# A change to a kernel

A Trainium2 kernel in raw Bass. Each change is traced through the code before it is run; then its result is given, and at the end why.

## The inputs

From the reference program:

~~~python
kernel_name = 'mk_metaformer_d2_conv_nchw128_r4_ab1854'
~~~

The reference program's inputs, by name, type and shape:

~~~text
x: float32 [2, 32, 64, 64]
L0_conv_e0b0c1: float32 [32, 32, 3, 3]
L0_conv_e0b0c2: float32 [32, 32, 3, 3]
L0_conv_e0b1c1: float32 [32, 32, 3, 3]
L0_conv_e0b1c2: float32 [32, 32, 3, 3]
L0_conv_e1b0c1: float32 [32, 32, 3, 3]
L0_conv_e1b0c2: float32 [32, 32, 3, 3]
L0_conv_e1b0ds: float32 [32, 32, 1, 1]
L0_conv_e1b1c1: float32 [32, 32, 3, 3]
L0_conv_e1b1c2: float32 [32, 32, 3, 3]
L0_conv_e2b0c1: float32 [32, 32, 3, 3]
L0_conv_e2b0c2: float32 [32, 32, 3, 3]
L0_conv_e2b0ds: float32 [32, 32, 1, 1]
L0_conv_e2b1c1: float32 [32, 32, 3, 3]
L0_conv_e2b1c2: float32 [32, 32, 3, 3]
L0_conv_dec0w: float32 [32, 32, 2, 2]
L0_conv_dec1w: float32 [32, 32, 2, 2]
L0_ffn_gate_w: float32 [16, 32]
L0_ffn_gate_b: float32 [16]
L0_ffn_weight1: float32 [16, 33, 128]
L0_ffn_weight2: float32 [16, 129, 32]
L1_conv_Wv: float32 [32, 32]
L1_conv_bv: float32 [32]
L1_conv_Wom: float32 [32, 108]
L1_conv_bom: float32 [108]
L1_conv_Wo: float32 [32, 32]
L1_conv_gamma: float32 [32]
L1_conv_beta: float32 [32]
L1_conv_Wc: float32 [32, 32]
L1_ffn_gate_w: float32 [16, 32]
L1_ffn_gate_b: float32 [16]
L1_ffn_weight1: float32 [16, 33, 128]
L1_ffn_weight2: float32 [16, 129, 32]
~~~

## The kernel

This version passes the check below. Parts that the changes do not touch are left out, as marked.

~~~python
import itertools
from contextlib import ExitStack
import numpy as np
import concourse.bass as bass
from concourse import mybir
F32 = mybir.dt.float32
I32 = mybir.dt.int32
ALU = mybir.AluOpType
ACT = mybir.ActivationFunctionType
AX_X = mybir.AxisListType.X
NI, C, HW = 2, 32, 64
R = 4
# ... lines 13 to 18 stand in the diff
LOW = -3.0e38
FAR = 1.0e30
G, K, CG = 4, 9, 8
SHIFT0 = -65
NSHIFT = 130
SPAN = 8
MAX_SPANS = (NSHIFT + SPAN - 1) // SPAN
MAX_PAIRS = NSHIFT // 2 + 1
MIN_TURNS = 2
NWORD = MAX_PAIRS * G * MAX_SPANS
MAX_TURNS = MAX_PAIRS * MAX_SPANS // 2 + 2
# ... lines 30 to 32 left out
TAPS = K * HW
# ... lines 34 to 37 left out
PROW = PY * CG
PLANE = PX * PROW
# ... lines 40 to 58 left out
CONST, NCONST = columns(
    ("ident", 128), ("chan_mean", 128), ("chan_mean4", 4), ("eps6", 1), ("eps5", 1), ("row_mean", 128), ("same_expert", 128), ("to_expert", 32),
    ("from_expert", 128), ("quarter", 4), ("parity", 2), ("rowsel", 4), ("colsel", 4), ("half", 4),
    ("stack", 64), ("ones", 128), ("steps", 2 * NSTEPS), ("shift", NSHIFT + 14), ("unit", 2), ("span", MAX_SPANS), ("odd", MAX_SPANS), ("bit", K),
# ... lines 63 to 65 left out
def constants():
# ... lines 67 to 97 left out
    put("odd", np.tile(512 * (np.arange(MAX_SPANS) % 2), (128, 1)))
# ... lines 99 to 115 left out
def metaformer_kernel(nc, x, convw, gate_w, gate_b, w1, w2, w2b, wcat, wo, gamma, beta,
                      wct, consts, tap_table, bias_rows, out):
    with ExitStack() as ctx:
        def sb(name, shape, dt=F32):
            return ctx.enter_context(nc.sbuf_tensor(name, shape, dt))
        def sem(name):
            return ctx.enter_context(nc.semaphore(name))
        planes = nc.dram_tensor("planes", [NI * G * PLANE], F32, kind="Internal").ap()
        X = sb("X", [128, COLS])
# ... lines 125 to 138 left out
        def area(at, n):
            return arena[:, at:at + n]
# ... lines 141 to 160 left out
        U = area(23296, COLS)
# ... lines 162 to 186 left out
        ROW = SLOTS * HW
# ... lines 188 to 193 left out
        PAIR = 2 * SLOTS * HW
        ax_flat = area(19200, 2 * PAIR)
        hys = [area(8960 + at, THIRD + HY) for at in (HW, 0)]
        axs = [area(19200 + at, 4 * SLOTS * HW).rearrange("p (b j t) -> p b j t", b=2, j=2) for at in (HW, 0)]
        SHT = U
        T2 = area(25344, COLS)
        VAL = area(27392, COLS)
        Zt = area(29440, COLS)
        Pt = area(36472, 2048).rearrange("p (i h t) -> p i h t", i=2, h=2)
# ... lines 203 to 209 stand in the diff
        reach = area(45068, 2 * G * MAX_SPANS * K).rearrange("p (h g i k) -> p h g i k", h=2, g=G, k=K)
        unit_taps = area(46292, G * MAX_SPANS)
        unit_rows = area(46360, 4 * G * MAX_SPANS).rearrange("p (h t) -> p h t", h=4)
        spread_in = area(43246, 144)[0:72, :].rearrange("p (h j) -> p h j", h=2)
        step_cmp = area(43390, 2 * NSTEPS)[0:72, :].rearrange("p (h s) -> p h s", h=2)
        extreme = area(43650, 2)
        box = area(43652, 144).rearrange("p (h a k) -> p h a k", h=2, k=K)
        base, top = area(43796, 8), area(43804, 8)
# ... lines 218 to 237 left out
        psA = ctx.enter_context(nc.psum_tensor("psA", [128, COLS], F32))
# ... lines 239 to 248 left out
        ln_std, ln_rstd, ln_out = sem("ln_std"), sem("ln_rstd"), sem("ln_out")
# ... lines 250 to 253 left out
        x_upd = sem("x_upd")
        f_gw, f_xt, f_xts, f_lg, f_lgs = sem("f_gw"), sem("f_xt"), sem("f_xts"), sem("f_lg"), sem("f_lgs")
        f_top, f_ex, f_cand, f_ct, f_pack = sem("f_top"), sem("f_ex"), sem("f_cand"), sem("f_ct"), sem("f_pack")
        f_back, f_msk, f_max, f_rest = sem("f_back"), sem("f_msk"), sem("f_max"), sem("f_rest")
        f_exp, f_chosen, f_cexp, f_den, f_rden, f_p = (sem("f_exp"), sem("f_chosen"), sem("f_cexp"), sem("f_den"),
                                                       sem("f_rden"), sem("f_p"))
        f_pt, f_pts, f_pool, f_own, f_sum, f_rep = (sem("f_pt"), sem("f_pts"), sem("f_pool"), sem("f_own"),
                                                    sem("f_sum"), sem("f_rep"))
        f_spread, f_bd, f_h, f_hb, f_ht = sem("f_spread"), sem("f_bd"), sem("f_h"), sem("f_hb"), sem("f_ht")
# ... lines 263 to 269 stand in the diff
        pads_zero, z_bank = sem("pads_zero"), sem("z_bank")
        hat_abs, hat_y, hy_ready, ax_ready, first_hats, own_shifts = (
            sem("hat_abs"), sem("hat_y"), sem("hy_ready"), sem("ax_ready"), sem("first_hats"), sem("own_shifts"))
        v_loaded = [sem("v_loaded0"), sem("v_loaded1")]
        p_ready, w_sum, m_ready, acc_sum, pe_turn = (sem("p_ready"), sem("w_sum"),
                                                               sem("m_ready"), sem("acc_sum"), sem("pe_turn"))
        act_turn, dve_turn, sp_turn = sem("act_turn"), sem("dve_turn"), sem("sp_turn")
        listed, d_bounds = sem("listed"), sem("d_bounds")
        hat_b, mask_done, third_zero = sem("hat_b"), sem("mask_done"), sem("third_zero")
        rows_begun, pool_turn = sem("rows_begun"), sem("pool_turn")
        d_smp, d_turn, d_val, d_wo, d_st, d_agg, d_mean, d_dev, d_varm = (
            sem("d_smp"), sem("d_turn"), sem("d_val"), sem("d_wo"), sem("d_st"), sem("d_agg"), sem("d_mean"), sem("d_dev"),
            sem("d_varm"))
        d_std, d_sc, d_bn, d_zs, d_wc = sem("d_std"), sem("d_sc"), sem("d_bn"), sem("d_zs"), sem("d_wc")
# ... lines 284 to 295 left out
        CONVS = [("e0b0c1", A[0], A[1], None, None, 64), ("e0b0c2", A[1], A[2], A[0], None, 64),
# ... lines 297 to 302 left out
        for i, cv in enumerate(CONVS):
# ... lines 304 to 311 left out
            return bank(psA, j % NQ)[:, 0:ny * size].rearrange("p (y x) -> p y x", x=size)
        T3 = Tw.rearrange("p (h v k m) -> p h v k m", h=2, v=len(S1), k=3)
        S3 = Sw.rearrange("p (h v k m) -> p h v k m", h=2, v=2, k=3)
        E3 = Ew.rearrange("p (v m) -> p v m", v=2)
        D3 = Dw.rearrange("p (v h l m) -> p v h l m", v=2, h=2, l=2)
        raw3 = raw[:, 0:RAW3].rearrange("p (v k e o) -> p v k e o", v=12, k=3, e=3)
        raw_ds = raw[:, RAW3:RAW3 + 64].rearrange("p (v o) -> p v o", v=2)
        raw_up = raw[:, RAW3 + 64:RAWN].rearrange("p (v l m) -> p v l m", v=2, l=2)
        W_ALL = 5 * 2 + 2 + 2 + 2 * R
# ... lines 321 to 327 stand in the diff
        def w_bank(b):
            return psA[:, 1024 * b:1024 * b + 1024].rearrange("p (n s y) -> p n s y", n=NI, s=SPAN)
        def acc_bank(g):
            return ln_bank(g)[:, 0:BANK]
        def offsets(axis, g):
            return OM[:, (axis * G + g) * K:(axis * G + g + 1) * K, :].rearrange("p k y -> p (k y)")
        def hold(eng, value, lo, hi, reg=None, at_least=None, at_most=None):
            reg = reg or eng.alloc_register(f"held{next(held)}")
            if at_most is None and at_least is None:
                eng.reg_mov(reg, value)
                return eng.snap(reg, min_val=lo, max_val=hi)
            raw_value = scratch_of(eng)
            eng.reg_mov(raw_value, value)
            if at_most is not None:
                eng.reg_alu(reg if at_least is None else raw_value, eng.snap(raw_value), at_most, op=ALU.min)
            if at_least is not None:
                eng.reg_alu(reg, eng.snap(raw_value), at_least, op=ALU.max)
            return eng.snap(reg, min_val=lo, max_val=hi)
# ... lines 346 to 357 left out
        def group_start(eng, g):
            found = []
            for i in (0, 2):
                reg = eng.alloc_register(f"start{next(held)}")
                eng.reg_load(reg, ranges[0:1, 4 * g + i:4 * g + i + 1])
                found.append(eng.snap(reg, min_val=0, max_val=TOP_SHIFT))
            return found
        def group_counts(eng, g, rows=False):
            reg = eng.alloc_register(f"counts{next(held)}")
            eng.reg_load(reg, counts[0:1, g:g + 1])
            both = eng.snap(reg, min_val=4 * MIN_TURNS + 4096 * SPAN, max_val=4095 + 4096 * (NSHIFT + SPAN))
            turns, chunks = hold(eng, (both & 4095) >> 2, MIN_TURNS, MAX_TURNS), hold(eng, both >> 15, 1, MAX_SPANS)
            return (turns, chunks) if not rows else (turns, chunks, hold(eng, (both >> 12) - (2 * SPAN - 2), 0, NSHIFT + SPAN))
        def rows_behind(eng, g, ic, yrows):
            return hold(eng, yrows - ic * SPAN, 2, SPAN, reg=None, at_least=2, at_most=SPAN)
        def first_rows(g):
            return g % 2 * HY
        def rows_of_chunk(eng, g, ic, regs, name):
            return hold(eng, (ic & 1) * (THIRD - first_rows(g)) + first_rows(g), 0, THIRD, reg=regs[name])
        def load(eng, reg, table, at):
            eng.reg_load(reg, table[0:1, bass.ds(at, 1)])
            return eng.snap(reg, min_val=0, max_val=(1 << 31) - 1)
        def unit_word(eng, regs, at, name="word"):
            return load(eng, regs[name], words, at)
        def row_pairs(eng, word, reg):
            return hold(eng, word >> 16 & 15, 1, SPAN // 2, reg=reg)
        def tap_pairs(eng, word, reg):
            return hold(eng, word >> 12 & 15, 1, 5, reg=reg)
        UNIT = G * MAX_SPANS
        def jump_of(eng, regs, word):
            j = hold(eng, word >> 23, 0, 255, reg=regs["jump"])
            return j, hold(eng, j, 0, 1, reg=regs["has"], at_most=1)
# ... lines 390 to 393 left out
        def unit_at(eng, regs, name):
            return hold(eng, eng.snap(regs[name]), 0, NWORD - 1, reg=regs["index"], at_most=NWORD - 1)
        def units_of_chunk(eng, regs, g, ic, nc, taken=0):
            n = hold(eng, load(eng, regs["count"], unit_count, ic + g * MAX_SPANS) - taken, 1, MAX_PAIRS, reg=regs["count"])
            last = hold(eng, (ic + 1 < nc) * -1 + 1, 0, 1, reg=regs["last"])
            return hold(eng, n + last * (eng.snap(regs["left"]) - n), 1, 2 * MAX_TURNS, reg=regs["count"], at_least=1)
# ... lines 400 to 402 left out
                    .then_inc(ffn_in, 16)
            sp.dma_start(own, consts[:, NCST:]).then_inc(ffn_in, 16)
            for n in range(NI):
                sp.dma_start(W1b[16 * n:16 * n + 16], w1[f, :, C, :]).then_inc(ffn_in, 16)
            sp.dma_start(W2s, w2[f, :, 0:HID].rearrange("e h o -> h e o")).then_inc(ffn_in, 16)
            sp.dma_start(W2b, w2b[f]).then_inc(ffn_in, 16)
            sp.dma_start(gb, bass.AP(gate_b.tensor, f * EXP, [[0, 8], [1, EXP], [1, 1]])).then_inc(ffn_in, 16)
            for r in range(R):
                sp.dma_start(graw[32 * r:32 * r + 32, :], gate_w[f]).then_inc(ffn_in, 16)
# ... lines 412 to 418 stand in the diff
                for b in range(2):
                    sp.wait_ge(v_loaded[b], hold(sp, sp.snap(regs["units"]) * 16, 0, 1 << 20))
                    sp.sem_inc(sp_turn, 1)
            for n in range(NI):
                dst = bass.AP(planes.tensor, n * G * PLANE - SHIFT0 * PROW - SHIFT0 * CG,
                              [[PROW, HW], [PLANE, G], [1, HW * CG]])
                sp.dma_start(dst, VAL4[64 * n:64 * n + 64].rearrange("p g y c -> p g (y c)")).then_inc(d_vst, 16)
            sp.wait_ge(d_vst, 32 * (l + 1))
            sp.wait_ge(d_rng, l + 1)
            def load_rows(b, g, x, y):
                for j in range(2):
                    src = bass.AP(planes.tensor, g * PLANE + x * PROW + y * CG + j * PROW,
                                  [[PROW, HW], [G * PLANE, NI], [1, VN]])
                    sp.dma_start(Vt[64 * j:64 * j + 64, b], src).then_inc(v_loaded[b], 16)
            def weighed(b):
                count = row_pairs(sp, sp.snap(regs[f"word{b}"], min_val=0, max_val=(1 << 31) - 1), regs["rows"])
# ... lines 435 to 445 left out
            for g in range(G):
# ... lines 447 to 453 left out
                for b in range(2):
                    unit_word(sp, regs, g * MAX_SPANS + UNIT * b, f"word{b}")
                with sp.Fori(1, m):
                    for b in range(2):
                        weighed(b)
                        j, has = jump_of(sp, regs, sp.snap(regs[f"word{1 - b}"], min_val=0, max_val=(1 << 31) - 1))
# ... lines 460 to 462 left out
                        unit_word(sp, regs, unit_at(sp, regs, "at"), f"word{b}")
                        load_rows(b, g, hold(sp, sp.snap(regs["x"]), 0, TOP_SHIFT + 6, reg=regs["x_at"], at_most=TOP_SHIFT + 6),
                                  hold(sp, sp.snap(regs["y"]), 0, TOP_SHIFT, reg=regs["y_at"], at_most=TOP_SHIFT))
# ... lines 466 to 470 left out
        def load_image(eng, n):
            for r in range(R):
                src = bass.AP(x.tensor, n * C * HW * HW + r * HW, [[HW * HW, C], [R * HW, NY], [1, HW]])
                eng.dma_start(X[32 * r:32 * r + 32, n * 1024:(n + 1) * 1024].rearrange("p (y x) -> p y x", x=HW), src)\
                    .then_inc(x_in[n], 16)
        def store(eng, quadrants):
            for q in range(NQ):
                eng.wait_ge(x_upd, 3 * NQ + q + 1)
                n, half = divmod(q, 2)
                for r in quadrants:
                    dst = bass.AP(out.tensor, n * C * HW * HW + half * 8 * R * HW + r * HW,
                                  [[HW * HW, C], [R * HW, 8], [1, HW]])
                    eng.dma_start(dst, bank(X, q)[32 * r:32 * r + 32, :].rearrange("p (y x) -> p y x", x=HW))\
                        .then_inc(stored, 16)
        @block.sync
        def _(sp):
# ... lines 487 to 503 left out
            sp.wait_ge(hy_ready, hold(sp, sp.snap(regs["spans"]) + 1, 1, 1 << 12, at_least=1))
# ... lines 505 to 508 left out
        def dcn_pool(pool, l, regs):
            planes_of = OM.rearrange("p j y -> p (j y)")
            if l == 0:
                pool.wait_ge(ln_out, 3 * NQ)
# ... lines 513 to 525 left out
            for g in range(G):
                m, nc_, yrows = counted[g]
                if g < G - 1:
                    counted.append(group_counts(pool, g + 1, rows=True))
                    if g > 0:
                        pool.wait_ge(rows_begun, hold(pool, pool.snap(regs["units"]) + (-1), 1, 1 << 20, reg=regs["turns"], at_least=1))
                        pool.sem_inc(pool_turn, 1)
                    list_units(g + 1, counted[g + 1][0])
                def mask(ng):
                    return planes_of[:, (ng + 2 * G) * TAPS:(ng + 2 * G + 1) * TAPS].rearrange("p (s t) -> p s t", s=1)
                pool.reg_mov(regs["left"], m * 2)
                if g < G - 1:
# ... lines 538 to 544 stand in the diff
                            pool.wait_ge(hat_y, 2 * ((G - 1) * l + g) + 1 + k // 2)
                        for s in range(2 * k, 2 * k + 2):
                            at = first_rows(g + 1) + s * ROW
                            h = hy[:, at:at + ROW].rearrange("p (s t) -> p s t", s=1)[:, :, HW:HW + TAPS]
                            pool.tensor_tensor(h, h, mask(g + 1), ALU.mult).then_inc(mask_done, 1)
                    pool.reg_add(regs["masks"], regs["masks"], SPAN)
                with pool.Fori(0, nc_) as ic:
                    rows = rows_behind(pool, g, ic, yrows)
                    to = rows_of_chunk(pool, g, ic + 1, regs, "to")
                    pool.reg_mov(regs["at"], to)
                    n = units_of_chunk(pool, regs, g, ic, nc_)
                    pool.wait_ge(rows_begun, hold(pool, pool.snap(regs["units"]) + (1 < n), 1, 1 << 20, reg=regs["turns"], at_least=1))
# ... lines 557 to 571 left out
        def _(pool):
            regs = registers(pool, "index", "word", "jump", "has", "count", "last", "left", "units", "masks", "hats", "to", "at", "turns")
# ... lines 574 to 582 left out
            def scaled_copy(dst, src, by):
                if made[0]:
                    pool.wait_ge(w_ready, made[0])
                pool.tensor_scalar(dst, src, by, None, ALU.mult).then_inc(w_ready, 1)
# ... lines 587 to 619 left out
        def banded_act(act):
            act.wait_ge(w_zero, 1)
            act.wait_ge(raw_in, 16 * R)
            for one in BANDS[0]:
                dst, src = band(0, *one)
                act.activation(dst, src, ACT.Copy, scale=BN_S).then_inc(t_ready, 1)
        def banded_dve(dve):
            dve.wait_ge(w_zero, 1)
            dve.wait_ge(raw_in, 16 * R)
            for one in BANDS[1]:
                dst, src = band(1, *one)
                dve.tensor_scalar(dst, src, BN_S, None, ALU.mult).then_inc(t_ready, 1)
        def ln_bank(q):
            return [psW[:, 0], psW[:, 1], T0, T1][q]
        def ln_pe(pe, i, src, ready):
            for q in range(NQ):
                ready(pe, q)
                pe.matmul(bank(psA, q), const("chan_mean"), bank(src, q), start=True, stop=True)\
# ... lines 638 to 657 left out
        def ln_dve(dve, i, src, ready, dst, after=None, beside=None):
            for q in range(NQ):
                ready(dve, q)
                dve.wait_ge(ln_mean, NQ * i + q + 1)
                dve.tensor_tensor(bank(XCt, q), bank(src, q), bank(psA, q), ALU.subtract).then_inc(ln_cent, 1)
# ... lines 663 to 671 left out
            for q in range(NQ):
                dve.wait_ge(ln_wide, NQ * i + q + 1)
                dve.tensor_tensor(dst(q), rows_of(XCt, q), rows_of(psA, q), ALU.mult).then_inc(ln_out, 1)
# ... lines 675 to 681 left out
        def unet_pe(pe):
# ... lines 683 to 689 left out
            for j, (i, n, y0, ny) in enumerate(CHUNKS):
                name, src, _, res, ds_src, size = CONVS[i]
# ... lines 692 to 700 left out
                if name in S1:
                    v = S1.index(name)
                    for k in range(3):
                        mm = pair(ps, (T3[:, 0, v, k, :], T3[:, 1, v, k, :]), windows(src, n, y0, ny, 1, k),
# ... lines 705 to 713 left out
                else:
                    pe.wait_ge(w_ready, W_ALL)
                    v = S2.index(name)
                    for b in range(2):
                        for k in range(3):
                            w = S3[:, b, v, k, :]
                            x = [windows(src, n, 2 * y0 + h, ny, 2, k, size)[b] for h in range(2)]
# ... lines 721 to 745 left out
        def unet_act(act):
            for q in range(NQ):
# ... lines 748 to 750 left out
                act.wait_ge(ln_out, q + 1)
                act.activation(A[0][0][TOP, n, y0:y0 + 8, 1:65], u[TOP], ACT.Copy).then_inc(x0_top, 1)
                act.activation(A[0][0][LAST, n, y0 + 1:y0 + 9, 1:65], u[LAST], ACT.Copy).then_inc(x0_top, 1)
                act.activation(A[0][1][0:32, n, y0:y0 + 8, 1:65], u[0:32], ACT.Copy).then_inc(x0_top, 1)
            for j, (i, n, y0, ny) in enumerate(CHUNKS):
# ... lines 756 to 760 left out
        def x0_below(dve):
            def after(q):
# ... lines 763 to 765 left out
                for qq in (q - 1, q):
                    y0 = 8 * (qq % 2)
                    u = bank(U, qq).rearrange("p (y x) -> p y x", x=HW)
                    dve.wait_ge(ln_out, qq + 1)
# ... lines 770 to 772 left out
        def unet_dve(dve):
            for j, (i, n, y0, ny) in enumerate(CHUNKS):
# ... lines 775 to 790 left out
                if 6 <= i <= 7:
                    q = 2 * (i - 6) + n
                    m, y = q // 2, q % 2 * 8
                    dst = bank(X, q).rearrange("p (y x) -> p y x", x=HW)
                    for rows, dy in ((TOP, 0), (LAST, 1)):
                        dve.scalar_tensor_tensor(out=dst[rows], in0=A[0][0][rows, m, y + dy:y + dy + 8, 1:65], scalar=BN_S,
                                                 in1=dst[rows], op0=ALU.mult, op1=ALU.add).then_inc(f0_added, 1)
# ... lines 798 to 829 left out
        def ffn_pe(pe, f):
# ... lines 831 to 836 left out
            for pr in range(NQ):
                pe.wait_ge(ln_out, NQ * (1 if f == 0 else 3) + pr + 1)
# ... lines 839 to 906 left out
        def ffn_act(act, f):
            if f == 0:
                act.wait_ge(planes_zero, 16)
            for q in range(NQ):
                act.wait_ge(f_xt, NQ * f + q + 1)
                act.activation(XTs[:, 4 * q:4 * q + 4, :].rearrange("p j m -> p (j m)"), ln_bank(q)[:, 0:BANK], ACT.Copy)\
# ... lines 913 to 918 left out
            for b in range(2):
                act.wait_ge(f_pt, 2 * f + b + 1)
                act.activation(PTs[:, 4 * b:4 * b + 4, :].rearrange("p j m -> p (j m)"), psW[:, b, :], ACT.Copy)\
# ... lines 922 to 1013 left out
        def value_rows(i):
            y0, ny = OM_GROUPS[i]
            ps = psB if i % 2 == 0 else psA
            return (VAL4_rows[:, R * y0:R * (y0 + ny)].rearrange("p (t r) g c -> p t r g c", r=R),
                    ps[:, :].rearrange("p (r w) -> p r w", r=R)[:, :, 0:140 * ny].rearrange("p r (t j) -> p t r j", j=140)[:, :, :, 108:140].rearrange("p t r (g c) -> p t r g c", g=G))
        def om_rows(i):
            y0, ny = OM_GROUPS[i]
            return slice(R * y0, R * (y0 + ny))
        def dcn_pe(pe, l, regs):
            src = U if l == 0 else T2
# ... lines 1024 to 1037 stand in the diff
                              biases[rows, 0:ny, :].rearrange("p t j -> p (t j)"), start=True, stop=False,
                              skip_group_check=True, tile_position=(32 * r, 0))
                for t in range(ny):
                    for r in range(R):
                        rows = slice(32 * r, 32 * r + 32)
                        mm = pe.matmul(om_bank(i, r)[:, 140 * t:140 * t + 140], src[rows, 2 * HW * (y0 + t):2 * HW * (y0 + t + 1)], Wcat[rows, :],
                                       start=False, stop=t == ny - 1, skip_group_check=True, tile_position=(32 * r, 0))
                mm.then_inc(d_om, 1)
            pe.wait_ge(d_seen, 2 * (l + 1))
# ... lines 1047 to 1068 left out
            def sums(b, behind=None):
                word = pe.snap(regs["word"], min_val=0, max_val=(1 << 31) - 1)
                row_pairs(pe, word, regs[f"rows{b}"])
                pairs = tap_pairs(pe, word, regs["pairs"])
# ... lines 1073 to 1076 left out
                if behind is None:
                    j, has = jump_of(pe, regs, word)
# ... lines 1079 to 1082 left out
                with pe.Fori(0, pairs):
                    for part, (i, h0, h1) in enumerate(TAP_PARTS):
# ... lines 1085 to 1095 left out
            def accumulate(g, b):
                with pe.Fori(0, pe.snap(regs[f"rows{b}"], min_val=1, max_val=SPAN // 2)):
                    for part, (i, h0, h1) in enumerate(ROW_PARTS):
# ... lines 1099 to 1114 left out
                    accumulate(g, 1)
                sums(1, (g + 1) * MAX_SPANS if g < G - 1 else 0)
                accumulate(g, 0)
                if g < G - 1:
                    sums(0)
                accumulate(g, 1)
            pe.wait_ge(d_smp, NQ * (l + 1))
            for b in range(NY):
                mm = pe.transpose(psA[:, 128 * b:128 * b + 128], SMP[:, 128 * b:128 * b + 128], ident)
# ... lines 1124 to 1130 stand in the diff
            pe.wait_ge(d_dev, 3 * l + 3)
            pe.matmul(T1[:, 0:1], const("row_mean"), small[:, 10:11], start=True, stop=True).then_inc(d_varm, 1)
            for n in range(12):
                rest(psW[:, 0])
            if l == 1:
                for q in range(NQ):
                    pe.wait_ge(d_zs, q + 1)
                    pe.matmul(bank(psA, q), Wc_bd[:, :], bank(Zt, q), start=True, stop=True).then_inc(d_wc, 1)
        def val_out(k):
            return (VAL.rearrange("p (n b x) -> p b n x", n=NI, b=NY)[:, 4 * k:4 * k + 4],
                    bank(psA, k).rearrange("p (b n x) -> p b n x", b=4, n=NI))
        def smp_out(g):
            return (SMP.rearrange("p (y g c) -> p g y c", g=G, c=CG)[:, g],
                    acc_bank(g).rearrange("p (y c) -> p y c", c=CG))
        def dcn_act(act, l, regs):
            if l > 0:
                act.wait_ge(hy_ready, hold(act, act.snap(regs["spans"]) + 1, 1, 1 << 12))
            for i in range(NOM):
# ... lines 1149 to 1154 stand in the diff
            def own_at(at):
                return lambda i: own_shift[:, at + i:at + i + 1]
            def hats(dst, src, column, done, due=None):
                n = dst.shape[1]
                for i in range(n):
                    act.activation(dst[:, i], src, ACT.Abs, bias=column(i)).then_inc(hat_abs, 1)
                act.reg_add(regs["abses"], regs["abses"], n)
                act.wait_ge(hat_abs, act.snap(regs["abses"]))
                act.sem_inc(act_turn, 1)
# ... lines 1164 to 1166 left out
                act.activation(dst, dst, ACT.Relu, bias=1.0, scale=-1.0).then_inc(done, 1)
            def pair_hats(b, g, column):
                hats(ax[:, b, :, HW:HW + TAPS], planes_of[:, g * TAPS:g * TAPS + TAPS], column, ax_ready)
            def unit_hats(g, column, due):
                pair = act.snap(regs["pair"], min_val=0, max_val=PAIR)
                dst = ax_flat[:, bass.ds(pair, PAIR)].rearrange("p (j t) -> p j t", j=2)[:, :, HW:HW + TAPS]
                hats(dst, planes_of[:, bass.ds(g * TAPS, TAPS)], column, ax_ready, due)
                act.reg_mov(regs["pair"], act.snap(regs["pair"]) * -1 + PAIR)
            def row_hats(to, g, column, s0, n, done):
                dst = hy[:, to + s0 * ROW:to + (s0 + n) * ROW].rearrange("p (s t) -> p s t", s=n)
                hats(dst[:, :, HW:HW + TAPS], planes_of[:, bass.ds(g * TAPS + G * TAPS, TAPS)], column, done)
            def row_behind(g, s):
                at = act.snap(regs["row_at"], min_val=0, max_val=THIRD + HY - ROW)
                dst = hy[:, bass.ds(at, ROW)].rearrange("p (s t) -> p s t", s=1)[:, :, HW:HW + TAPS]
                y = hold(act, act.snap(regs["y"]) + s, 0, TOP_SHIFT + SPAN, reg=regs["next_y"], at_most=TOP_SHIFT + SPAN)
                act.activation(dst[:, 0], planes_of[:, (g + G) * TAPS:(g + G + 1) * TAPS], ACT.Abs, bias=shift_at(y)(0)).then_inc(hat_abs, 1)
# ... lines 1183 to 1185 left out
                act.activation(dst, dst, ACT.Relu, bias=1.0, scale=-1.0).then_inc(hat_b, 1)
                act.reg_add(regs["row_at"], regs["row_at"], ROW)
            def multiplied():
                word = act.snap(regs["word"], min_val=0, max_val=(1 << 31) - 1)
                act.reg_add(regs["steps"], regs["steps"], row_pairs(act, word, regs["rows"]) * ROW_LEAD)
                act.reg_add(regs["taps"], regs["taps"], tap_pairs(act, word, regs["rows"]) * TAP_LEAD)
# ... lines 1192 to 1196 left out
            act.wait_ge(d_act, OM_ACT * (l + 1))
# ... lines 1198 to 1205 left out
            for g in range(G):
# ... lines 1207 to 1211 left out
                if g == 0:
                    act.wait_ge(listed, hold(act, act.snap(regs["units"]), 1, 1 << 20, at_least=1))
# ... lines 1214 to 1218 left out
                unit_word(act, regs, g * MAX_SPANS + UNIT, "coming")
                def unit_step():
                    multiplied()
                    coming = act.snap(regs["coming"], min_val=0, max_val=(1 << 31) - 1)
                    j, has = jump_of(act, regs, coming)
                    act.reg_mov(regs["at"], index_behind(act.snap(regs["at"]), j, has))
                    act.reg_mov(regs["x"], shift_behind(act.snap(regs["x"]), j, has))
                    act.reg_mov(regs["word"], coming)
                    unit_word(act, regs, unit_at(act, regs, "at"), "coming")
                    act.reg_add(regs["left"], regs["left"], -1)
                    left = act.snap(regs["left"], min_val=0, max_val=2 * MAX_TURNS)
                    done = hold(act, left < 2, 0, 1, reg=regs["done"])
                    act.reg_mov(regs["due"], act.snap(regs["due"]) + has + done * (left - has))
                    due = hold(act, act.snap(regs["due"]), 0, 1 << 12, reg=regs["due_at"], at_least=0)
                    x = act.snap(regs["x"])
                    at = hold(act, x + done * (nx + 2 - left * 2 - x), 0, TOP_SHIFT + 6, reg=regs["x_at"], at_most=TOP_SHIFT + 6)
                    unit_hats(hold(act, done + g, g, g + 1, reg=regs["next_g"]) if after else g, shift_at(at), due)
                unit_step()
                if g > 0:
                    act.wait_ge(hy_ready, hold(act, act.snap(regs["spans"]) + 1, 1, 1 << 12))
# ... lines 1239 to 1252 left out
            act.wait_ge(hy_ready, hold(act, act.snap(regs["spans"]) + 1, 1, 1 << 12))
            act.sem_inc(act_turn, 1)
            act.wait_ge(acc_sum, act.snap(regs["steps"]) + ROW_LEAD)
            for g in range(1, G, 2):
                dst, src = smp_out(g)
                act.activation(dst, src, ACT.Copy).then_inc(d_smp, 1)
            act.wait_ge(words_read, l + 1)
            for k in range(1, NQ, 2):
                act.wait_ge(d_turn, NQ * l + k + 1)
                dst, src = val_out(k)
                act.activation(dst, src, ACT.Copy).then_inc(d_val, 1)
            act.wait_ge(d_varm, l + 1)
# ... lines 1265 to 1271 stand in the diff
                else:
                    act.activation(bank(Zt, q), bank(psA, q), ACT.Identity, bias=small[:, 14:15],
                                   scale=small[:, 13:14]).then_inc(d_bn, 1)
        def dcn_dve(dve, l, regs):
            if l == 0:
                dve.wait_ge(small_in, 16 * (4 * R + 3))
                rs = const("rowsel")
                for w, i in ((Wo_bd, 0), (Wc_bd, 1)):
# ... lines 1280 to 1285 left out
                dve.wait_ge(ln_out, 3 * NQ)
                dve.memset(hy_pad, 0.0).then_inc(pads_zero, 1)
                dve.memset(ax_pad, 0.0).then_inc(pads_zero, 1)
                dve.memset(zero_bank, 0.0).then_inc(z_bank, 1)
                dve.memset(jump, 0).then_inc(pads_zero, 1)
                dve.sem_inc(hy_ready, 1)
            else:
                dve.wait_ge(hy_ready, hold(dve, dve.snap(regs["chunks"]) + 1, 1, 1 << 12, at_least=1))
                dve.sem_inc(dve_turn, 1)
                dve.wait_ge(ax_ready, dve.snap(regs["hats"]))
                dve.sem_inc(dve_turn, 1)
                for b in range(2):
# ... lines 1298 to 1306 stand in the diff
            def step(ins):
                ins.then_inc(d_cmp, 1)
                own[0] += 1
            def settle():
                dve.wait_ge(d_cmp, OWN_STEPS * l + own[0])
            dve.wait_ge(d_bounds, OM_BOUNDS * (l + 1))
            for h, op in enumerate((ALU.min, ALU.max)):
                dve.tensor_reduce(seen[:, 72 * h:72 * h + 72], seen_part[:, h].rearrange("p i j -> p j i"), AX_X, op).then_inc(d_seen, 1)
            dve.wait_ge(d_tr, l + 1)
            for h, op in enumerate((ALU.min, ALU.max)):
# ... lines 1317 to 1337 left out
            for h, v in enumerate((base, top)):
# ... lines 1339 to 1349 left out
            for h, v in enumerate((-200.0, 1.0)):
# ... lines 1351 to 1364 left out
            for h, v in enumerate((-200.0, 1.0)):
# ... lines 1366 to 1385 left out
            first, last, height, count = [unit_rows[:, h] for h in range(4)]
            step(dve.tensor_scalar(first, first, 200.0, 0.0, ALU.add, ALU.max))
# ... lines 1388 to 1390 left out
            step(dve.tensor_scalar(first, first, float(SPAN - 1), None, ALU.min))
            step(dve.scalar_tensor_tensor(out=hull[:, 1], in0=hull[:, 1], scalar=-1.0, in1=hull[:, 0], op0=ALU.add, op1=ALU.max))
            settle()
            step(dve.tensor_tensor(height, last, first, ALU.subtract))
# ... lines 1395 to 1399 left out
            step(dve.tensor_tensor(unit_taps.rearrange("p (g i) -> p g i", g=G), unit_taps.rearrange("p (g i) -> p g i", g=G),
                                   const("odd").rearrange("p (g i) -> p g i", g=1).broadcast_to([128, G, MAX_SPANS]), ALU.add))
# ... lines 1402 to 1404 left out
            step(dve.tensor_scalar(hull_unit, hull_unit, 1, None, ALU.logical_shift_right))
# ... lines 1406 to 1419 left out
            step(dve.tensor_tensor(first, first, last, ALU.min))
# ... lines 1421 to 1423 left out
            step(dve.scalar_tensor_tensor(out=unit_words, in0=first, scalar=1048576.0, in1=unit_taps, op0=ALU.mult, op1=ALU.add))
# ... lines 1425 to 1427 left out
                dve.wait_ge(pads_zero, 3)
            settle()
            step(dve.scalar_tensor_tensor(out=counts[:, :], in0=total[0:1], scalar=2.0, in1=extent[0:1, G:2 * G], op0=ALU.mult,
                                          op1=ALU.add))
            dve.tensor_tensor(unit_words.rearrange("p (g i) -> p g i", g=G), unit_words.rearrange("p (g i) -> p g i", g=G), jump,
                              ALU.bitwise_or).then_inc(d_cols, 1)
            settle()
            def held_in(name, top, low=0):
                return dve.snap(regs[name], min_val=low, max_val=top)
# ... lines 1437 to 1444 stand in the diff
            def second_tap(b):
                dve.reg_alu(regs["second"], regs[f"list{b}"], 240, op=ALU.bitwise_and)
            masks = OM.rearrange("p j y -> p (j y)")[:, 2 * G * TAPS:2 * G * TAPS + TAPS]
            chunks = []
            for k in range(4):
                at = first_rows(0) + 2 * k * ROW
                h = hy[:, at:at + 2 * ROW].rearrange("p (s t) -> p s t", s=2)[:, :, HW:HW + TAPS]
                dve.wait_ge(first_hats, 4 * l + k + 1)
                ins = dve.tensor_tensor(h, h, masks.rearrange("p (s t) -> p s t", s=1).broadcast_to([128, 2, TAPS]), ALU.mult)
                chunks += [group_counts(dve, g) for g in ((0,), (1,), (2, 3), ())[k]]
            step(ins)
            dve.wait_ge(d_words, 16 * (l + 1))
# ... lines 1457 to 1467 stand in the diff
                with dve.Fori(0, held_in(f"pairs{b}", 5, 1)):
                    for part, (i, h0, h1) in enumerate(TAP_PARTS):
                        if h0 == 0:
                            slot = held_in("second", 16 * K) * (HW // 16) if i else held_in("first", K - 1) * HW
                        along_y = hys[i][:, bass.ds(rows_at, HY)].rearrange("p (h s t) -> p h s t", h=1, s=SPAN)[:, :, :, bass.ds(slot, HW)]
                        along_x = axs[i][:, b, h0:h1, bass.ds(slot, HW)].rearrange("p h (s y) -> p h s y", s=1)
                        dve.tensor_tensor(Pt[:, i, h0:h1].rearrange("p h (s y) -> p h s y", s=SPAN),
                                          along_y.broadcast_to([128, h1 - h0, SPAN, HW]),
# ... lines 1476 to 1481 left out
                        elif part == 2:
                            dve.reg_alu(regs[f"list{b}"], regs[f"list{b}"], 8, op=ALU.logical_shift_right)
                            first_tap(b)
                        dve.reg_add(regs["slots"], regs["slots"], 1)
            def weigh(b, g):
                dve.reg_alu(regs["taken"], regs[f"word{b}"], 16, op=ALU.logical_shift_right)
                dve.reg_alu(regs["bound"], regs["taken"], 15, op=ALU.bitwise_and)
                dve.reg_alu(regs["taken"], regs[f"word{b}"], 20, op=ALU.logical_shift_right)
                dve.reg_alu(regs["step"], regs["taken"], 7, op=ALU.bitwise_and)
                dve.sem_inc(rows_begun, 1)
                dve.wait_ge(v_loaded[b], dve.snap(regs["loads"]) + (32 - 16 * b))
                dve.reg_add(regs["loads"], regs["loads"], 16)
                with dve.Fori(0, held_in("bound", SPAN // 2, 1)):
                    s = held_in("step", SPAN - 2)
                    for part, (i, h0, h1) in enumerate(ROW_PARTS):
                        w = psA[:, 1024 * b:1024 * b + 1024].rearrange("p (h t) -> p h t", h=2)[:, h0:h1, bass.ds((s + i) * HW, HW)]
                        v = Vt[:, b, h0:h1, bass.ds((s + i) * CG, HW * CG)]
                        dve.tensor_tensor(Mt[:, i, h0:h1].rearrange("p h (y c) -> p h y c", c=CG), v.rearrange("p h (y c) -> p h y c", c=CG),
                                          w.rearrange("p h (y c) -> p h y c", c=1).broadcast_to([128, h1 - h0, HW, CG]), ALU.mult)\
# ... lines 1501 to 1511 stand in the diff
            def from_list(g):
                return lambda: load(dve, regs["coming"], listed_words[g % 2],
                                    dve.snap(regs["at"], min_val=0, max_val=MAX_PAIRS * MAX_SPANS + 3))
            def rows_in(b):
                return dve.snap(regs[f"rows{b}"], min_val=0, max_val=THIRD)
            dve.reg_mov(regs["rows1"], first_rows(0))
            for g in range(G):
# ... lines 1519 to 1525 stand in the diff
                else:
                    dve.reg_add(regs["units"], regs["units"], m * 2)
                    dve.wait_ge(listed, hold(dve, dve.snap(regs["units"]), 1, 1 << 20, at_least=1))
                    dve.sem_inc(dve_turn, 1)
                dve.reg_add(regs["chunks"], regs["chunks"], nc_)
                dve.reg_mov(regs["at"], 2)
                with dve.Fori(1, m):
                    weights(1, rows_in(1), from_list(g))
# ... lines 1534 to 1538 left out
                weights(1, rows_in(1), lambda: unit_word(dve, regs, behind, "coming"))
                weigh(0, g + 1)
                if g < G - 1:
                    weights(0, first_rows(g + 1), lambda: unit_word(dve, regs, behind + UNIT, "coming"))
                weigh(1, g + 1)
            dve.reg_add(regs["hats"], regs["hats"], 2)
            dve.reg_add(regs["loads"], regs["loads"], 32)
            dve.wait_ge(hy_ready, hold(dve, dve.snap(regs["chunks"]) + 1, 1, 1 << 12, at_least=1))
            dve.sem_inc(dve_turn, 1)
            dve.wait_ge(acc_sum, dve.snap(regs["steps"]) + (ROW_LEAD - 1))
            for g in range(0, G, 2):
                dst, src = smp_out(g)
                dve.tensor_copy(dst, src).then_inc(d_smp, 1)
            dve.wait_ge(words_read, l + 1)
            for k in range(0, NQ, 2):
# ... lines 1554 to 1561 stand in the diff
            dve.wait_ge(d_mean, l + 1)
            dve.tensor_tensor(small[:, 12:13], small[:, 8:9], T0[:, 0:1], ALU.subtract).then_inc(d_dev, 1)
            dve.wait_ge(d_dev, 3 * l + 1)
            dve.tensor_tensor(small[:, 12:13], small[:, 12:13], small[:, 12:13], ALU.mult).then_inc(d_dev, 1)
            dve.wait_ge(d_dev, 3 * l + 2)
            dve.wait_ge(d_agg, l + 1)
            dve.tensor_tensor(small[:, 10:11], small[:, 12:13], small[:, 9:10], ALU.add).then_inc(d_dev, 1)
            dve.wait_ge(d_std, l + 1)
# ... lines 1570 to 1576 left out
            if l == 1:
                for q in range(NQ):
                    dve.wait_ge(d_bn, NQ + q + 1)
# ... lines 1580 to 1586 left out
        def _(pe):
            pe.wait_ge(ln_cst_in, 16)
            regs = registers(pe, "taps", "steps", "word", "pairs", "rows0", "rows1", "jump", "has", "index", "at")
# ... lines 1590 to 1600 left out
        def _(act):
            load_image(act, 1)
            act.wait_ge(ln_cst_in, 16)
            regs = registers(act, "due", "due_at", "units", "abses", "to", "row_at", "at", "y", "next_y", "taps", "steps", "spans", "word", "coming", "rows", "count", "last", "left",
# ... lines 1605 to 1619 left out
        def _(dve):
            dve.memset(biases[:, :, :], 0.0).then_inc(biases_zero, 1)
            dve.wait_ge(ln_cst_in, 16)
            regs = registers(dve, "slots", "steps", "hats", "loads", "word0", "word1", "list0", "list1", "pairs0", "pairs1", "first",
                             "second", "taken", "coming", "step", "bound", "rows0", "rows1", "at", "odd", "units", "chunks")
# ... lines 1625 to 1688 left out
~~~

## The check

Each version is built for the chip and then run in the instruction-level simulator with its race detector on. The run must end, and the outputs must be finite and agree with the reference within bounds. A version can fail by a data race, a semaphore race, a deadlock, NaN or inf, wrong values, a read of memory that it has not written, or a refusal by the build. The simulator fills memory that was never written with NaN and refuses most reads of bytes that still belong to an earlier tile.

## Change 1, to the kernel above

~~~diff
--- before.py
+++ after.py
@@ -13,6 +13,7 @@
 NY = HW // R
 COLS = NI * NY * HW
 BANK = 512
+BY_HALF = (0, 2, 1, 3)
 NQ = COLS // BANK
 EXP, TOPK, HID = 16, 8, 128
 TOK = 1024
@@ -203,7 +204,7 @@
         Mt = area(38520, 2048).rearrange("p (i h t) -> p i h t", i=2, h=2)
         Vt = area(40568, 2 * NI * VN).rearrange("p (b n t) -> p b n t", b=2, n=NI)
         seen = area(43100, 144)
-        seen_part = area(45068, 144 * 6).rearrange("p (h i j) -> p h i j", h=2, j=72)
+        seen_part = area(45068, 144 * 6).rearrange("p (h j i) -> p h i j", h=2, j=72)
         tally = area(43244, 2)
         words = area(26800, NWORD)[0:1, :].bitcast(I32)
         unit_words = area(45000, G * MAX_SPANS).bitcast(I32)
@@ -263,7 +264,7 @@
         f_gelu, f_o, f_ob, f_ot, f_obs, f_y = (sem("f_gelu"), sem("f_o"), sem("f_ob"), sem("f_ot"), sem("f_obs"),
                                                sem("f_y"))
         f_one = sem("f_one")
-        d_om, d_act, d_dve, d_vst = sem("d_om"), sem("d_om_act"), sem("d_om_dve"), sem("d_vst")
+        d_om, d_act, d_vst = sem("d_om"), sem("d_om_act"), sem("d_vst")
         d_seen, d_tr, d_spread, d_bc, d_rng, d_cmp = (sem("d_seen"), sem("d_tr"), sem("d_spread"), sem("d_bc"),
                                                       sem("d_rng"), sem("d_cmp"))
         d_cols, d_words, words_read = sem("d_cols"), sem("d_words"), sem("words_read")
@@ -321,7 +322,7 @@
         block = ctx.enter_context(nc.Block())
         OM_GROUPS = [(0, 3), (3, 3), (6, 3), (9, 3), (12, 3), (15, 1)]
         NOM = len(OM_GROUPS)
-        OM_ACT, OM_DVE, OM_BOUNDS = NOM, NOM, 2 * NOM
+        OM_ACT, OM_BOUNDS = 2 * NOM, 2 * NOM
         OWN_STEPS = 65
         def om_bank(i, r):
             return ln_bank(r) if i % 2 == 0 else bank(psA, r)
@@ -412,7 +413,6 @@
         FFN_IN = 16 * (5 + NI + 3 + R)
         def dcn_sync(sp, l, regs):
             sp.wait_ge(d_act, OM_ACT * (l + 1))
-            sp.wait_ge(d_dve, OM_DVE * (l + 1))
             if l == 0:
                 sp.wait_ge(planes_zero, 16)
             else:
@@ -538,7 +538,7 @@
                     early = hold(pool, units_of_chunk(pool, regs, g, 0, nc_) - 1, 1, 2 * MAX_TURNS, at_least=1)
                     begun = pool.snap(regs["units"])
                     for k in range(4):
-                        first = hold(pool, early, 1, k + 1, reg=regs["turns"], at_most=k + 1, at_least=1)
+                        first = hold(pool, early, 1, 2 + k // 2, reg=regs["turns"], at_most=2 + k // 2, at_least=1)
                         pool.wait_ge(rows_begun, hold(pool, begun + first, 1, 1 << 20, reg=regs["turns"], at_least=1))
                         pool.sem_inc(pool_turn, 1)
                         if k % 2 == 0:
@@ -1024,14 +1024,12 @@
             if l == 0:
                 pe.wait_ge(small_in, 16 * (4 * R + 3))
             for i, (y0, ny) in enumerate(OM_GROUPS):
-                q = 3 if i == 0 else 4
                 if l == 0:
-                    pe.wait_ge(ln_out, 2 * NQ + q)
+                    pe.wait_ge(ln_out, 2 * NQ + (3 if i == 0 else 4))
                 else:
-                    pe.wait_ge(d_bn, q)
+                    pe.wait_ge(d_bn, 2 if i == 0 else 4)
                 if i >= 2:
-                    pe.wait_ge(d_act, OM_ACT * l + i - 1)
-                    pe.wait_ge(d_dve, OM_DVE * l + i - 1)
+                    pe.wait_ge(d_act, OM_ACT * l + 2 * (i - 1))
                 for r in range(R):
                     rows = slice(32 * r, 32 * r + 32)
                     pe.matmul(om_bank(i, r)[:, 0:140 * ny], const("ones")[rows],
@@ -1124,7 +1122,7 @@
                 if b % 4 == 3:
                     mm.then_inc(d_turn, 1)
             pe.wait_ge(d_val, NQ * (l + 1))
-            for q in range(NQ):
+            for q in BY_HALF:
                 pe.matmul(bank(psA, q), Wo_bd[:, :], bank(VAL, q), start=True, stop=True).then_inc(d_wo, 1)
             pe.wait_ge(d_agg, l + 1)
             pe.matmul(T0[:, 0:1], const("row_mean"), small[:, 8:9], start=True, stop=True).then_inc(d_mean, 1)
@@ -1149,6 +1147,8 @@
                 act.wait_ge(d_om, NOM * l + i + 1)
                 dst = OM[:, :, om_rows(i)].rearrange("p j (t r) -> p j t r", r=R)
                 act.activation(dst, om_in(i, 0, 108), ACT.Copy).then_inc(d_act, 1)
+                dst, src = value_rows(i)
+                act.activation(dst, src, ACT.Copy).then_inc(d_act, 1)
             planes_of = OM.rearrange("p j y -> p (j y)")
             def shift_at(at):
                 return lambda i: const("shift")[:, bass.ds(at + i, 1)]
@@ -1265,7 +1265,7 @@
             act.wait_ge(d_dev, 3 * l + 3)
             act.activation(small[:, 11:12], T1[:, 0:1], ACT.Sqrt, bias=const("eps5")).then_inc(d_std, 1)
             act.wait_ge(d_sc, 4 * l + 4)
-            for q in range(NQ):
+            for q in BY_HALF if l == 0 else range(NQ):
                 if l == 0:
                     act.activation(block_rows(T2, q), rows_of(psA, q), ACT.Relu, bias=small[:, 14:15],
                                    scale=small[:, 13:14]).then_inc(d_bn, 1)
@@ -1298,9 +1298,7 @@
                     dve.wait_ge(v_loaded[b], dve.snap(regs["loads"]))
                     dve.sem_inc(dve_turn, 1)
             for i in range(NOM):
-                dve.wait_ge(d_om, NOM * l + i + 1)
-                dve.wait_ge(d_act, OM_ACT * l + i + 1)
-                dve.tensor_copy(*value_rows(i)).then_inc(d_dve, 1)
+                dve.wait_ge(d_act, OM_ACT * l + 2 * i + 1)
                 for h, op in enumerate((ALU.min, ALU.max)):
                     dve.tensor_reduce(seen_part[:, h, i], OM[:, 0:72, om_rows(i)], AX_X, op).then_inc(d_bounds, 1)
             own = [0]
@@ -1437,8 +1435,8 @@
             def fetch_list(b, word):
                 dve.reg_alu(regs["taken"], regs[word], 511, op=ALU.bitwise_and)
                 dve.reg_load(regs[f"list{b}"], tap_lut[0:1, bass.ds(held_in("taken", 511), 1)])
-            def count_pairs(b):
-                dve.reg_alu(regs["taken"], regs[f"word{b}"], 12, op=ALU.logical_shift_right)
+            def count_pairs(b, word):
+                dve.reg_alu(regs["taken"], regs[word], 12, op=ALU.logical_shift_right)
                 dve.reg_alu(regs[f"pairs{b}"], regs["taken"], 15, op=ALU.bitwise_and)
             def first_tap(b):
                 dve.reg_alu(regs["first"], regs[f"list{b}"], 15, op=ALU.bitwise_and)
@@ -1457,11 +1455,10 @@
             for b in range(2):
                 unit_word(dve, regs, UNIT * b, f"word{b}")
                 fetch_list(b, f"word{b}")
-                count_pairs(b)
+                count_pairs(b, f"word{b}")
             settle()
             assert own[0] == OWN_STEPS, own[0]
             def weights(b, rows_at, load_next=None):
-                first_tap(b)
                 dve.reg_add(regs["hats"], regs["hats"], 1)
                 dve.wait_ge(ax_ready, dve.snap(regs["hats"]))
                 dve.sem_inc(dve_turn, 1)
@@ -1501,11 +1498,12 @@
                             .wait_op(acc_sum, regs["steps"], "sem-ge").then_inc(m_ready, 1)
                         if part == 0:
                             fetch_list(b, "coming")
+                            count_pairs(b, "coming")
+                            dve.reg_alu(regs["taken"], regs["coming"], 9, op=ALU.logical_shift_right)
+                            dve.reg_alu(regs["odd"], regs["taken"], 1, op=ALU.bitwise_and)
+                            first_tap(b)
                         elif part == 1:
                             dve.reg_mov(regs[f"word{b}"], regs["coming"])
-                            count_pairs(b)
-                            dve.reg_alu(regs["taken"], regs[f"word{b}"], 9, op=ALU.logical_shift_right)
-                            dve.reg_alu(regs["odd"], regs["taken"], 1, op=ALU.bitwise_and)
                             dve.reg_mov(regs[f"rows{b}"], held_in("odd", 1) * (THIRD - first_rows(g)) + first_rows(g))
                         dve.reg_add(regs["steps"], regs["steps"], 1)
                     dve.reg_add(regs["step"], regs["step"], 2)
@@ -1519,7 +1517,9 @@
                 m, nc_ = chunks[g]
                 behind = min(g + 1, G - 1) * MAX_SPANS
                 if g == 0:
+                    first_tap(0)
                     weights(0, first_rows(0))
+                    first_tap(1)
                     dve.wait_ge(listed, dve.snap(regs["units"]) + 3)
                     dve.sem_inc(dve_turn, 1)
                     dve.reg_add(regs["units"], regs["units"], m * 2)
@@ -1554,8 +1554,8 @@
                 dve.wait_ge(d_turn, NQ * l + k + 1)
                 dst, src = val_out(k)
                 dve.tensor_copy(dst, src).then_inc(d_val, 1)
-            for q in range(NQ):
-                dve.wait_ge(d_wo, NQ * l + q + 1)
+            for k, q in enumerate(BY_HALF):
+                dve.wait_ge(d_wo, NQ * l + k + 1)
                 dve.bn_stats(stats[:, q, :], bank(psA, q)).then_inc(d_st, 1)
             dve.wait_ge(d_st, NQ * (l + 1))
             dve.bn_aggr(small[:, 8:10], stats[:, :, :]).then_inc(d_agg, 1)
~~~

### Trace

1. Hunks in order.
- `BY_HALF = (0, 2, 1, 3)`: new Python constant.
- `seen_part`: the same 864 columns at 45068, with the split changed from `(h i j)` to `(h j i)`, j=72, so i=6.
- `d_dve` is dropped from the semaphores.
- `OM_ACT` goes from NOM=6 to 12; `OM_DVE` goes; `OM_BOUNDS` stays 12.
- `dcn_sync`: the `d_dve` wait goes.
- Pool: the `first` clamp changes from k+1 to 2+k//2.
- `dcn_pe`: `d_bn` 3 becomes 2 for i=0; the bank-reuse wait becomes `d_act` 12l+2(i-1).
- The `d_wo` matmuls run in BY_HALF order over psA banks.
- `dcn_act`: a second ACT copy per group, `value_rows(i)`.
- ACT bn/Relu: BY_HALF order for l=0.
- `dcn_dve`: the value copy goes; the wait becomes `d_act` 12l+2i+1.
- `count_pairs` takes a word name; the `first_tap(b)` at the top of `weights` goes; `weigh` prefetches pairs, odd and first at part 0.
- g==0: explicit `first_tap(0)` and `first_tap(1)`.
- `bn_stats`: order BY_HALF, wait k+1.

2. `BY_HALF`: (0,2,1,3) is a permutation of the four banks, so each loop over it touches every bank once.

3. `seen_part` layout. Before: `[128, 2, 6, 72]`. After: `[128, 2, 72, 6]`, the same 864 columns. The writer is a context line of a later hunk, therefore unaltered: `dve.tensor_reduce(seen_part[:, h, i], OM[:, 0:72, om_rows(i)], AX_X, op)`. Does `[:, h, i]` still name 72 values? Axis 2 is now j, so `seen_part[:, 0, 0]` is `[128, 6]`. Input for i=0: `om_rows(0)` is slice(0, 12), so OM gives `[128, 72, 12]`, and reducing X gives 72 results per partition. The output operand has 6. For i=5 (y0=15, ny=1) the input is `[128, 72, 4]`: again 72 results against 6. The destination should have been the j run at stride 6, and no printed line selects that.

4. The reader: `dve.tensor_reduce(seen[:, 72 * h:72 * h + 72], seen_part[:, h].rearrange("p i j -> p j i"), AX_X, op)`. This line is printed outside the diff and unaltered. `seen_part[:, h]` is now `[128, 72, 6]`; the pattern names are only labels, so the swap gives `[128, 6, 72]`. Reducing the last axis gives 6 results, into a destination of 72 columns. Both ends disagree in shape, so the reader does not undo the writer. Had the two been consistent, a plain relabelling could have been harmless; here neither is.

5. What does such an instruction do? The Trainium skill, on DVE write accounting, says that dst writes must match the dst pattern exactly, and that a program writing more or fewer elements hangs the engine. So a reduce of 72 results into a 6-element pattern is no legal instruction. A builder or simulator comparing output shape `[128, 6]` with reduced shape `[128, 72]` rejects it at the first `seen_part` reduce of the build. The checking code itself is not printed.

6. `d_dve` removal, `OM_ACT`=12. ACT increments `d_act` twice per group: after group i the count is 12l+2i+2. `act.wait_ge(d_act, OM_ACT * (l + 1))` then means all 12. `dcn_sync` waits the same 12 before reading VAL4, and the value copy is among those increments. This closes.

7. Pool clamp. k=0..3 gave caps 1,2,3,4; now 2,2,3,3, each still bounded by `early`. k=3 is looser by one, k=0 stricter by one. The mask multiply still has a `hat_y` wait among its printed lines, though the rest of that loop is partly left out. Nothing printed turns this into a failure; the deciding neighbours are left out.

8. PE reuse of banks. i=2 reuses the banks of group 0: the wait `d_act` ≥ 12l+2 is both ACT reads of group 0, the OM copy and the value copy. i=5 waits 12l+8, groups 0 to 3 done. DVE no longer reads those banks, so dropping its wait loses nothing.

9. `d_bn` 2 for i=0, l=1. Group 0 needs block rows 0..2 of both images, held in banks 0 and 2 (q = 2n + half). ACT's l=0 order 0,2 delivers those at counts 1 and 2. Its matmuls go to `ln_bank`, whereas the remaining Relus read psA; group 1, which writes psA, waits for 4. T1 is read by the Sqrt earlier on ACT, ahead of the Relus. The order holds.

10. `d_wo` and `bn_stats`. PE increments after banks 0,2,1,3; DVE waits 4l+1..4l+4 in the same order and writes `stats[:, q]`. For k=1 it reads bank 2 at count 2, which is right. ACT's l=1 loop keeps range order, matching `NQ + q + 1` on DVE.

11. DVE bounds wait. `d_act` ≥ 12l+2i+1 is met by the OM copy of group i, since all increments come from ACT, which the skill describes as strict FIFO. ACT's value copy may run beside DVE's reduce: it writes VAL4 and reads PSUM, while the reduce reads OM in SBUF. No overlap.

12. Register prefetch. Start: `first_tap(0)`, `weights(0)`, `first_tap(1)`, then the loop begins with `weights(1)`. The tail printed is `weights(1)`, `weigh(0)`, `weights(0)`, `weigh(1)`: `weigh(0)` leaves `first` from list0 ahead of `weights(0)`, and `weigh(1)` leaves list1 for the next g's `weights(1)`. `pairs{b}` is consumed only by `weights(b)`, and "coming" is loaded in the preceding `weights`. `taken` is rewritten before each use. In the last trip of `weigh` the same values are recomputed, harmlessly. The loop's middle lines are left out.

13. Weighing. The synchronisation and register changes close as far as printed. The certain fault is the half-made layout change: `seen_part[:, h, i]` is `[128, 6]` against 72 results, and the reader is mismatched the other way. It is met on every schedule, as soon as the instruction is constructed. The forecast is a refusal by the build on operand shapes; a weaker checker would leave an execution stop or wrong bounds instead.

Verdict before the run: the build refuses it (chance of passing: 4 in 100).

### Result

The version passed the check.

## Why change 1 passed

A near version failed with a data race:

~~~text
PsumBankConflict: PSUM bank conflict (core 0): PE WRITE(psA) and the earlier Activation READ(psA) both use PSUM bank 1, partitions 0-31, and nothing orders them: the earlier instruction is Activation instruction #269 and engine PE is only synchronized with Activation instructions through #268.
Prior Instruction I-13081 : ACT Activation out=[dt.float32@arena_set+26368:[[47300, 128], [128, 8], [1, 64]]] in=[dt.float32@psA_set+512:[[2048, 128], [1, 512]], dt.float32@small_set+14:[[16, 128], [1, 1]], dt.float32@small_set+13:[[16, 128], [1, 1]], 0] func=ActivationFunctionType.Relu  update:S[d_bn]++1
[cut]
~~~

From that version to this one:

~~~diff
--- before.py
+++ after.py
@@ -1028,5 +1028,5 @@
                     pe.wait_ge(ln_out, 2 * NQ + (3 if i == 0 else 4))
                 else:
-                    pe.wait_ge(d_bn, 2 if i < 2 else 4)
+                    pe.wait_ge(d_bn, 2 if i == 0 else 4)
                 if i >= 2:
                     pe.wait_ge(d_act, OM_ACT * l + 2 * (i - 1))
~~~

The easiest place to break was the earlier start of layer 1's offset matmuls: `pe.wait_ge(d_bn, 2 if i == 0 else 4)`. `om_bank` sends group 0 to `ln_bank(r)`, that is `psW`, T0 and T1; group 1 goes to `bank(psA, r)`. ACT's layer-0 Relus read `psA` in the order 0, 2, 1, 3, one `d_bn` increment each. A count of 2 means that banks 0 and 2 are done, and those hold the half-image that groups 0 and 1 need. Group 0 writes no `psA`, so 2 is enough. Group 1 writes all four banks of `psA`, so it needs 4.

The near version used `2 if i < 2`. Its message names a PE write to `psA` bank 1 against Activation #269, a Relu reading `psA_set+512`, with PE synchronized only through #268. In that order bank 1 is the third Relu, just past a count of 2. The data was ready; the bank was not free.

The deciding rule is that two engines may not use one PSUM bank and quadrant unordered. The message applies it, and the Trainium skill's PSUM page states it. The `seen_part` change is consistent: its output pattern is still `p h i j`.

On a chip. No chip run of this version is shown, and a pass in the simulator leaves that open.

The trace in hindsight. Step 3 went wrong. It took `rearrange("p (h j i) -> p h i j", h=2, j=72)` as leaving axes `[128, 2, 72, 6]`. Only the left-hand grouping changed; the right-hand side still orders the axes p, h, i, j, so the shape stays `[128, 2, 6, 72]`. `seen_part[:, h, i]` is therefore still 72 values, now at stride 6, which is exactly the run that step 3 said no line selects. Reading the text after the arrow would have shown it.

Step 4 falls with it: `"p i j -> p j i"` yields `[128, 72, 6]`, now with i contiguous, and reduces to 72. Step 5's exact-count rule is sound but is not violated. Step 13's certain refusal rested on these alone. Step 9 did reach the line that matters, including group 1 waiting for 4, and its counts recount correctly, as do those of steps 6, 7, 8 and 10.

To carry over. When a rearrange changes only its left-hand grouping, work out shape from the right-hand side and strides from the left. When a wait is lowered for early data, check separately that the PSUM banks about to be written have been released.
